# A change to a kernel

A Trainium2 kernel in raw Bass. Each change is traced through the code before it is run; then its result is given, and at the end why.

## The inputs

The reference program's inputs, by name, type and shape:

~~~text
x: float32 [4, 256, 256]
itok_B_1_2: int32 [4]
itok_B_17_1546: int32 [4]
_lenS: int32 [4]
L0_cond_W_down: float32 [3, 256, 128]
L0_cond_b_down: float32 [3, 128]
L0_cond_W_up: float32 [3, 128, 256]
L0_cond_b_up: float32 [3, 256]
L0_cond_gamma: float32 [3, 256]
L0_cond_beta: float32 [3, 256]
L1_cond_Wq: float32 [256, 256]
L1_cond_Wk: float32 [256, 256]
L1_cond_Wv: float32 [256, 256]
L1_cond_Wp: float32 [256, 256]
L1_cond_bp: float32 [256]
L1_cond_cW1: float32 [256, 1024]
L1_cond_cb1: float32 [1024]
L1_cond_cW2: float32 [1024, 256]
L1_cond_cb2: float32 [256]
L1_cond_mW1: float32 [512, 1024]
L1_cond_mb1: float32 [1024]
L1_cond_mW2: float32 [1024, 256]
L1_cond_mb2: float32 [256]
L2_cond_W_down: float32 [3, 256, 128]
L2_cond_b_down: float32 [3, 128]
L2_cond_W_up: float32 [3, 128, 256]
L2_cond_b_up: float32 [3, 256]
L2_cond_ln_w: float32 [3, 256]
L2_cond_ln_b: float32 [3, 256]
L3_cond_W_down: float32 [3, 256, 128]
L3_cond_b_down: float32 [3, 128]
L3_cond_W_up: float32 [3, 128, 256]
L3_cond_b_up: float32 [3, 256]
L3_cond_gamma: float32 [3, 256]
L3_cond_beta: float32 [3, 256]
~~~

## The kernel

This version passes the check below. Parts that the changes do not touch are left out, as marked.

~~~python
from contextlib import ExitStack
import concourse.bass as bass
from concourse import mybir
P = 128
F32 = mybir.dt.float32
F32R = mybir.dt.float32r
I32 = mybir.dt.int32
ALU = mybir.AluOpType
ACT = mybir.ActivationFunctionType
AX_X = mybir.AxisListType.X
B, S, V = 4, 256, 256
KF = V // P
TT = S // P
CB = 2
NC = B // CB
CT = CB * S
HT = 4 * V // P
E = 3
LN_EPS = 1e-5
HI, LO = 0, 1
PASSES = ((HI, HI), (HI, LO), (LO, HI))
PIECE = 512
RAW_SLOTS = 6
ADP_SLOTS = 4
HID_SLOTS = 3
RING = 6
LAYERS = (0, 2, 3)
BD = {0: 0, 2: 5, 3: 10}
GAMMA = {0: 1, 2: 6}
BETA = {0: 3, 2: 8}
EV = 11
CB1, MB1, BP, CB2, MB2 = 0, HT, 2 * HT, 2 * HT + KF, 2 * HT + 2 * KF
SV = 2 * HT + 3 * KF
def splitter(piece):
    kind, i = piece
    if kind == "x" or (kind == "adp" and i[0] == 0) or (kind == "mn" and i < 2):
        return "AV"
    return "P"
def order():
    o = []
    def split(kind, i):
        o.append(("W", (kind, i)))
    for b in range(2):
        split("x", b)
        split("adp", (0, b))
        o.append(("D", (0, b)))
    split("mn", 2)
    split("mn", 3)
    chain = [("D",), ("U",), ("N",), ("MN",), ("T",), ("Y",), ("S", "E", "V"), ("PT",), ("A",)]
    weights = iter(range(20))
    done = {("D", 0), ("D", 1)}
    for step in range(B + len(chain)):
        for k in reversed(range(len(chain))):
            b = step - k
            if not 0 <= b < B:
                continue
            for kind in chain[k]:
                if (kind, b) in done:
                    continue
                if kind == "MN":
                    if b < 2:
                        o.append(("MN", b))
                    continue
                if kind == "D":
                    split("x", b)
                    split("adp", (0, b))
                    if b == 2:
                        split("mn", 0)
                        split("mn", 1)
                o.append((kind, (0, b) if kind in "DUNT" else b))
        if step >= 1:
            for i in range(2 if step < 9 else 1):
                n = next(weights, None)
                if n is not None:
                    split("w", n)
    late = [("W", ("w", n)) for n in weights]
    adapters = [("W", ("adp", (l, b))) for c in range(NC) for b in range(CB * c, CB * c + CB) for l in (2, 3)]
    def tail(bs):
        seq = [("D", 2), ("U", 2), ("N", 2), ("T", 2), ("D", 3), ("U", 3), ("F", 3)]
        out = []
        for step in range(len(seq) + len(bs) - 1):
            for k in reversed(range(len(seq))):
                if 0 <= step - k < len(bs):
                    out.append((seq[k][0], (seq[k][1], bs[step - k])))
        return out
    for c in range(NC):
        fill = late + adapters[:4] if c == 0 else []
        work = tail(range(0, CB)) if c == 1 else []
        mlp = []
        for ht in range(HT):
            mlp.append([("H1", (c, ht))] + ([("CMS", (c, ht - 1))] if ht else []))
        mlp.append([("CMS", (c, HT - 1)), ("CE", c)])
        mlp.append([("H2A", (c, 0)), ("H2A", (c, 1)), ("H2A", (c, 2)), ("H2B", (c, 0))])
        for ht in range(1, HT):
            nxt = [("H2A", (c, ht + 2))] if ht + 2 < HT else []
            mlp.append([("H2B", (c, ht)), ("MOD", (c, ht - 1))] + nxt)
        mlp.append([("MOD", (c, HT - 1))] + [("ME", b) for b in range(CB * c, CB * c + CB)])
        per = -(-len(work) // (len(mlp) - 3)) if work else 0
        for i, group in enumerate(mlp):
            o.extend(group)
            for _ in range(2):
                if fill:
                    o.append(fill.pop(0))
            if i >= 1 and work:
                o.extend(work[:per])
                del work[:per]
            if c == 1 and 9 <= i and adapters[4:]:
                o.append(adapters.pop(4))
        o.extend(fill + work)
        if c == 0:
            adapters = adapters
    o.extend(adapters[4:])
    o.extend(tail(range(CB, B)))
    assert len(set(o)) == len(o)
    return o
def build(nc, roles, codes, xs, weights, adapters, expert_vecs, expert_rows, vecs, out):
    ORDER = order()
    PIECES = [(*i, splitter(i)) for kind, i in ORDER if kind == "W"]
    nth_of, seen = {}, {}
    for kind, i in ORDER:
        seen[kind] = seen.get(kind, 0) + 1
        nth_of[(kind, i)] = seen[kind]
    def nth(kind, i):
        return nth_of[(kind, i)]
    bank_of, before = {}, {}
    last, n = [None] * RING, 0
    for kind, i in ORDER:
        if kind in ("D", "U", "T", "MN", "Y", "V", "S", "PT", "A", "H1", "H2A"):
            bank_of[(kind, i)] = n % RING
            before[(kind, i)] = last[n % RING]
            last[n % RING] = (kind, i)
            n += 1
    def hid(phase, c, ht):
        return (c * 2 + phase) * HT + ht
    slot_of, split_count, prev_in_slot = {}, {}, {}
    users = [None] * RAW_SLOTS
    counts = {"AV": 0, "P": 0}
    for n, (kind, i, who) in enumerate(PIECES):
        slot_of[(kind, i)] = n % RAW_SLOTS
        prev_in_slot[(kind, i)] = users[n % RAW_SLOTS]
        users[n % RAW_SLOTS] = (kind, i)
    who_of = {(k, i): w for k, i, w in PIECES}
    for kind, i in ORDER:
# ... lines 144 to 146 left out
    use_of_slot = {}
    for n, (kind, i, _) in enumerate(PIECES):
        use_of_slot[(kind, i)] = n // RAW_SLOTS + 1
# ... lines 150 to 152 left out
    with ExitStack() as ctx:
        def sb(name, shape, dt=F32):
            return ctx.enter_context(nc.sbuf_tensor(name, shape, dt))
        def sem(name):
            return ctx.enter_context(nc.semaphore(name))
        raw = sb("raw", [P, RAW_SLOTS, PIECE])
# ... lines 159 to 162 left out
        adp = sb("adp", [P, 2, ADP_SLOTS, PIECE], F32R)
        mn = sb("mn", [P, 2, 2, KF, V], F32R)
        xin = sb("xin", [P, 2, 2, KF, S], F32R)
        xmid = sb("xmid", [P, 2, 2, KF, S], F32R)
        res = sb("res", [P, B, KF, S])
        qk = sb("qk", [P, 2, KF, S], F32R)
        vv = sb("vv", [P, 2, 2, TT, V], F32R)
        prob = sb("prob", [P, TT, S])
# ... lines 171 to 173 left out
        hidden_full = sb("hidden_full", [P, 2, CT])
# ... lines 175 to 177 left out
        yn = sb("yn", [P, 2, TT, V])
        full = sb("full", [P, KF, S])
        gb = sb("gb", [P, 2, 2, V])
        rows = sb("rows", [P, 2, 3, V], F32R)
        ones_row = sb("ones_row", [P, B, P], F32R)
        ident_r = sb("ident_r", [P, P], F32R)
        ident = ident_r[:, :].bitcast(F32)
        ev = sb("ev", [P, B, EV])
        sv = sb("sv", [P, SV])
# ... lines 187 to 202 left out
        ring = [ctx.enter_context(nc.psum_tensor(f"ring{i}", [P, 512], F32)) for i in range(RING)]
        acc = ctx.enter_context(nc.psum_tensor("acc", [P, KF, CT], F32))
        def bank(kind, i, two=2):
            return ring[bank_of[(kind, i)]][:, :].rearrange("p (a b) -> p a b", a=two)
        s_raw = [sem(f"raw_landed{i}") for i in range(RAW_SLOTS)]
        s_vec, s_code, s_rows = sem("vecs_landed"), sem("codes_landed"), sem("rows_landed")
        s_ev = sem("expert_vecs_landed")
        s_gb = [sem(f"gamma_beta_landed{i}") for i in range(2)]
        s_out = sem("out_landed")
        act_w, dve_w, pool_hi, pool_w = sem("act_W_hi"), sem("dve_W_lo"), sem("pool_W_hi"), sem("pool_W_lo")
        pool_zero, pool_const = sem("pool_zeros"), sem("pool_constants")
        dve_const, dve_rows, dve_link = sem("dve_constants"), sem("dve_rows"), sem("dve_link")
        pe = {k: sem(f"pe_{k}") for k in ("D", "U", "T", "MN", "Y", "V", "S", "PT", "A", "hidden", "hidden_used")}
        act = {k: sem(f"act_{k}") for k in ("D", "N", "T", "MN", "Y", "V", "E", "PT", "A", "hidden", "CE")}
# ... lines 217 to 220 left out
        def freed(step):
# ... lines 222 to 238 left out
            return [(act["hidden"], 2 * (m + 1))]
        def split_done(piece):
            return (dve_w if who_of[piece] == "AV" else pool_w), split_count[piece]
        def split_target(piece, part):
            kind, i = piece
            if kind == "x":
                return xin[:, part, i % 2, :, :].rearrange("p a b -> p (a b)")
            if kind == "adp":
                return adp[:, part, adp_slot[i], :]
            if kind == "mn":
                return w4[:, part, 2 * i:2 * i + 2, :].rearrange("p a b -> p (a b)")
            if i < 4:
                return w1[:, part, 2 * i:2 * i + 2, :, :].rearrange("p a b c -> p (a b c)")
            if i < 8:
                return w2[:, part, 2 * (i - 4):2 * (i - 4) + 2, :].rearrange("p a b -> p (a b)")
            if i < 16:
                return w3[:, part, i - 8, :, :].rearrange("p a b -> p (a b)")
            return w4[:, part, 2 * (i - 16):2 * (i - 16) + 2, :].rearrange("p a b -> p (a b)")
        def target_free(piece):
            kind, i = piece
            if kind == "x" and i >= 2:
                return [(pe["U"], nth("U", (0, i - 2)))]
            if kind == "adp" and adp_before[i]:
                return [(pe["U"], nth("U", adp_before[i]))]
            if kind == "w" and i >= 16:
                return [(pe["MN"], 2)]
            return []
        def layer_in(l, b, part):
            return (xmid if l == 3 else xin)[:, part, b % 2]
        def attn_of(b, part, kf):
            return attn[:, b // CB, part, kf, (b % CB) * S:(b % CB + 1) * S]
        def pair(kind, i, part):
            return {"MN": mn[:, part, i % 2], "Y": qk[:, part], "V": vv[:, part, i % 2],
                    "PT": probT[:, part]}[kind]
        def layer_out(l, b):
            return res[:, b] if l == 0 else full
        li = {l: n for n, l in enumerate(LAYERS)}
        block = ctx.enter_context(nc.Block())
        @block.sync
        def _(sp):
            role = [sp.value_load(roles[0:1, b:b + 1], min_val=0, max_val=E - 1) for b in range(B)]
            def load(kind, i):
                slot = slot_of[(kind, i)]
                if prev_in_slot[(kind, i)]:
                    sp.wait_ge(*split_done(prev_in_slot[(kind, i)]))
                if kind == "adp":
                    src = adapters[bass.ds(role[i[1]] + E * li[i[0]], 1), :, :].rearrange("o p n -> p (o n)")
                else:
                    src = weights[{"mn": 0, "w": 4}[kind] + i, :, :]
                sp.dma_start(raw[:, slot, :], src).then_inc(s_raw[slot], 16)
            def gamma_beta(b):
                if b >= 2:
                    sp.wait_ge(dve["F"], 2 * nth("F", (3, b - 2)))
                sp.dma_start(gb[:, b % 2, :, :].rearrange("p a v -> p (a v)"),
                             expert_rows[bass.ds(role[b], 1), 3 * V:5 * V].partition_broadcast(P)
                             .rearrange("p o n -> p (o n)")).then_inc(s_gb[b % 2], 16)
            for n, (kind, i, _) in enumerate(PIECES):
                if kind != "x":
                    load(kind, i)
                if n == 1:
                    for b in range(B):
                        sp.dma_start(ev[:, b, :], expert_vecs[bass.ds(role[b], 1), :, :]
                                     .rearrange("o p n -> p (o n)")).then_inc(s_ev, 16)
                    for b in range(B):
                        sp.dma_start(full[b:b + 1, :, :].rearrange("p a b -> p (a b)"),
                                     expert_rows[bass.ds(role[b], 1), 0:2 * V]).then_inc(s_rows, 16)
                        sp.dma_start(yn[b:b + 1, 0, 0, :],
                                     expert_rows[bass.ds(role[b], 1), 2 * V:3 * V]).then_inc(s_rows, 16)
                if n == 20:
                    gamma_beta(0)
                    gamma_beta(1)
            for kind, i in ORDER:
                if kind != "F":
                    continue
                b = i[1]
                for tt in range(TT):
                    sp.wait_ge(dve["F"], TT * (nth("F", i) - 1) + tt + 1)
                    sp.dma_start(out[b, tt * P:(tt + 1) * P, :], res[:, b, tt, :]).then_inc(s_out, 16)
                if b < 2:
                    gamma_beta(b + 2)
            sp.wait_ge(s_out, 16 * B * TT)
        @block.gpsimd
        def _(pool):
            link = [0]
            def step(ins):
                link[0] += 1
                ins.then_inc(pool_eps, 1)
                pool.wait_ge(pool_eps, link[0])
            eye = yn[:, 1, 0, 0:P]
            pool.memset(eye, 0.0).then_inc(pool_zero, 1)
            pool.memset(prob[:, :, :], 1.0).then_inc(pool_zero, 1)
            pool.memset(mhalf[:, :], -0.5).then_inc(pool_const, 1)
            pool.iota(feat_i[:, :], pattern=[[P, KF]], base=0, channel_multiplier=1).then_inc(pool_const, 1)
            pool.wait_ge(pool_zero, 2)
            pool.affine_select(out=eye, in_=eye, compare_op=ALU.not_equal, fill=1.0, base=0,
                               pattern=[[-1, P]], channel_multiplier=1).then_inc(pool_const, 1)
            for b in range(B):
                pool.affine_select(out=prob[:, b // 2, (b % 2) * P:(b % 2 + 1) * P],
                                   in_=prob[:, b // 2, (b % 2) * P:(b % 2 + 1) * P],
                                   compare_op=ALU.is_equal, fill=0.0, base=-b,
                                   pattern=[[0, P]], channel_multiplier=1).then_inc(pool_const, 1)
            for kind, i in ORDER:
                if kind == "W" and who_of[i] == "P":
                    slot = slot_of[i]
                    pool.wait_ge(s_raw[slot], 16 * use_of_slot[i])
                    for s, v in target_free(i):
                        pool.wait_ge(s, v)
                    pool.tensor_scalar(split_target(i, HI), raw[:, slot, :], 1.0, 0.0, ALU.mult, ALU.add)\
                        .then_inc(pool_hi, 1)
                    pool.wait_ge(pool_hi, split_count[i])
                    pool.tensor_tensor(split_target(i, LO), raw[:, slot, :], split_target(i, HI).bitcast(F32),
                                       ALU.subtract).then_inc(pool_w, 1)
                if kind == "U":
                    n = li[i[0]]
                    pool.wait_ge(dve["U"], nth("U", i))
                    pool.tensor_tensor(rstd[:, n, i[1], :], veps[:, n, i[1], :], mhalf[:, :], ALU.pow)\
                        .then_inc(pool_rstd, 1)
        @block.scalar
        def _(a):
            for b in range(B):
                slot = slot_of[("x", b)]
                if prev_in_slot[("x", b)]:
                    continue
                a.dma_start(raw[:, slot, :], xs[b, :, :]).then_inc(s_raw[slot], 16)
            a.dma_start(code_i[:, :], codes.partition_broadcast(P).rearrange("p o n -> p (o n)")).then_inc(s_code, 16)
            a.dma_start(sv[:, :], vecs).then_inc(s_vec, 16)
            late_x = [b for b in range(B) if prev_in_slot[("x", b)]]
            def gelu_pair(hi, whole, src, bias, done):
                a.activation(hi, src, ACT.Gelu, bias=bias).then_inc(done, 1)
                a.activation(whole, src, ACT.Gelu, bias=bias).then_inc(done, 1)
            for kind, i in ORDER:
                if kind == "W" and who_of[i] == "AV":
                    slot = slot_of[i]
                    a.wait_ge(s_raw[slot], 16 * use_of_slot[i])
                    for s, v in target_free(i):
                        a.wait_ge(s, v)
                    a.activation(split_target(i, HI), raw[:, slot, :], ACT.Copy).then_inc(act_w, 1)
                    for b in late_x:
                        if prev_in_slot[("x", b)] == i:
                            a.wait_ge(*split_done(i))
                            s2 = slot_of[("x", b)]
                            a.dma_start(raw[:, s2, :], xs[b, :, :]).then_inc(s_raw[s2], 16)
                elif kind == "D":
                    l, b = i
                    k = nth("D", i)
                    if k == 1:
                        a.wait_ge(s_ev, 16 * B)
# ... lines 386 to 463 left out
        def _(v):
            link = [0]
            def step(ins):
                link[0] += 1
                ins.then_inc(dve_link, 1)
                v.wait_ge(dve_link, link[0])
            v.wait_ge(pool_const, 3 + B)
            v.tensor_copy(ident_r[:, :], yn[:, 1, 0, 0:P]).then_inc(dve_rows, 1)
            v.tensor_copy(ones_row[:, :, :].rearrange("p b n -> p (b n)"),
                          prob[:, :, :].rearrange("p a b -> p (a b)")).then_inc(dve_const, 1)
            def bias_rows():
                v.memset(rows[:, :, :, :].bitcast(F32), 0.0).then_inc(dve_link, 1)
                link[0] += 1
                v.wait_ge(dve_link, link[0])
                v.wait_ge(s_rows, 32 * B)
                v.tensor_copy(rows[0:B, HI, 0:2, :], full[0:B, :, :]).then_inc(dve_link, 1)
                v.tensor_copy(rows[0:B, HI, 2, :], yn[0:B, 0, 0, :]).then_inc(dve_link, 1)
                link[0] += 2
                v.wait_ge(dve_link, link[0])
                step(v.tensor_tensor(rows[0:B, LO, 0:2, :], full[0:B, :, :], rows[0:B, HI, 0:2, :].bitcast(F32),
                                     ALU.subtract))
                v.tensor_tensor(rows[0:B, LO, 2, :], yn[0:B, 0, 0, :], rows[0:B, HI, 2, :].bitcast(F32),
                                ALU.subtract).then_inc(dve_rows, 1)
            def cms_biases():
                v.wait_ge(s_code, 16)
                v.wait_ge(s_vec, 16)
                step(v.tensor_copy(code_f[:, :], code_i[:, :]))
                step(v.tensor_copy(feat_f[:, :], feat_i[:, :]))
                for kf in range(KF):
                    step(v.tensor_scalar(cbias[:, kf, :], code_f[:, :], feat_f[:, kf:kf + 1],
                                         sv[:, CB2 + kf:CB2 + kf + 1], ALU.is_equal, ALU.add))
                    ins = v.tensor_scalar(rbias[:, kf, :], cbias[:, kf, :], sv[:, MB2 + kf:MB2 + kf + 1], None, ALU.add)
                    if kf == 0:
                        step(ins)
                ins.then_inc(dve_const, 1)
            for kind, i in ORDER:
                if kind == "W" and who_of[i] == "AV":
                    v.wait_ge(act_w, split_count[i])
                    v.tensor_tensor(split_target(i, LO), raw[:, slot_of[i], :], split_target(i, HI).bitcast(F32),
                                    ALU.subtract).then_inc(dve_w, 1)
                elif kind == "D":
                    k = nth("D", i)
                    if k == 1:
                        bias_rows()
                    v.wait_ge(act["D"], 2 * k)
                    v.tensor_tensor(act_h[:, k % 2, LO, :], act_full[:, :], act_h[:, k % 2, HI, :].bitcast(F32),
                                    ALU.subtract).then_inc(dve["D"], 1)
                elif kind == "U":
                    l, b = i
# ... lines 513 to 542 left out
                    v.tensor_copy(xmid[:, HI, b % 2], layer_out(l, b)[:, :, :]).then_inc(dve["T"], 1)
# ... lines 544 to 546 left out
                elif kind in ("MN", "Y", "V", "PT"):
                    v.wait_ge(act[kind], nth(kind, i))
                    v.tensor_tensor(pair(kind, i, LO), bank(kind, i), pair(kind, i, HI).bitcast(F32),
                                    ALU.subtract).then_inc(dve[kind], 1)
                elif kind == "S":
                    v.wait_ge(pe["S"], nth("S", i))
                    step(v.tensor_reduce(smax[:, i, :], bank("S", i), AX_X, ALU.max))
                    v.tensor_scalar(nmax[:, i, :], smax[:, i, :], -V ** -0.5, None, ALU.mult).then_inc(dve["max"], 1)
                elif kind == "E":
                    v.wait_ge(act["E"], TT * nth("E", i))
# ... lines 557 to 560 left out
                    if i == B - 1:
                        cms_biases()
# ... lines 563 to 565 left out
                        v.scalar_tensor_tensor(out=attn_of(i, LO, kf), in0=bank("A", i)[:, kf, :],
                                               scalar=sv[:, BP + kf:BP + kf + 1], in1=attn_of(i, HI, kf).bitcast(F32),
                                               op0=ALU.add, op1=ALU.subtract).then_inc(dve["A"], 1)
# ... lines 569 to 605 left out
                    v.tensor_scalar(res[:, i], res[:, i], 0.0, 1.0, ALU.max, ALU.min).then_inc(dve["ME"], 1)
# ... lines 607 to 609 left out
                elif kind == "F":
# ... lines 611 to 614 left out
                    v.wait_ge(s_gb[b % 2], 16 * (b // 2 + 1))
                    for tt in range(TT):
                        step(v.scalar_tensor_tensor(out=res[:, b, tt, :], in0=bank("U", i)[:, tt, :],
                                                    scalar=mv[:, n, b, tt, 0:1], in1=gb[:, b % 2, 0, :],
                                                    op0=ALU.subtract, op1=ALU.mult))
# ... lines 620 to 623 left out
        def _(t):
            def take(step):
                if before[step]:
                    for s, n in freed(before[step]):
                        t.wait_ge(s, n)
            def products(out, pairs):
                todo = [(lhs(p), rhs(q)) for lhs, rhs in pairs for p, q in PASSES]
                for n, (l, r) in enumerate(todo):
                    ins = t.matmul(out, l, r, start=(n == 0), stop=(n == len(todo) - 1))
                return ins
            for kind, i in ORDER:
# ... lines 635 to 649 left out
                elif kind == "U":
# ... lines 651 to 655 left out
                    for tt in range(TT):
                        o = bank("U", i)[:, tt, :]
                        t.matmul(o, ones_row[:, b, :], rows[:, HI, li[l], :], start=True, stop=False)
                        t.matmul(o, ones_row[:, b, :], rows[:, LO, li[l], :], start=False, stop=False)
# ... lines 660 to 773 left out
def kernel(**inputs):
# ... lines 775 to 779 left out
    def tiles(w):
        return w.reshape(w.shape[0] // P, P, w.shape[1]).transpose(1, 0, 2)
    def columns(*vecs):
        return np.concatenate([u.reshape(-1, P).T for u in vecs], axis=1)
    def cut(w):
        return w.reshape(P, -1, PIECE).transpose(1, 0, 2)
    def hidden_tiles(w):
        k, h = w.shape
        return w.reshape(k // P, P, h // P, P).transpose(1, 2, 0, 3).reshape(P, -1)
    weights = np.concatenate([
        np.stack([tiles(a["L1_cond_" + n].T if n != "Wp" else a["L1_cond_Wp"]).reshape(P, PIECE)
                  for n in ("Wq", "Wk", "Wv", "Wp")]),
        cut(hidden_tiles(a["L1_cond_cW1"])), cut(tiles(a["L1_cond_cW2"]).reshape(P, -1)),
        cut(hidden_tiles(a["L1_cond_mW1"])), cut(tiles(a["L1_cond_mW2"]).reshape(P, -1))])
    adapters = np.stack([
        np.concatenate([tiles(a[f"L{l}_cond_W_down"][e]).reshape(P, -1), a[f"L{l}_cond_W_up"][e]], axis=1)
        for l in LAYERS for e in range(E)])
    expert_vecs = np.stack([columns(
        a["L0_cond_b_down"][e], a["L0_cond_gamma"][e], a["L0_cond_beta"][e],
        a["L2_cond_b_down"][e], a["L2_cond_ln_w"][e], a["L2_cond_ln_b"][e],
        a["L3_cond_b_down"][e]) for e in range(E)])
    expert_rows = np.concatenate([a["L0_cond_b_up"], a["L2_cond_b_up"], a["L3_cond_b_up"],
                                  a["L3_cond_gamma"], a["L3_cond_beta"]], axis=1)
    vecs = columns(*(a["L1_cond_" + n] for n in ("cb1", "mb1", "bp", "cb2", "mb2")))
    xs = a["x"].transpose(0, 2, 1).reshape(B, KF, P, S).transpose(0, 2, 1, 3).reshape(B, P, KF * S)
    arrays = {
        "roles": a["itok_B_1_2"].reshape(1, B), "codes": a["itok_B_17_1546"].reshape(1, B),
        "xs": xs, "weights": weights, "adapters": adapters, "expert_vecs": expert_vecs,
# ... lines 808 to 810 left out
    args = [nc.dram_tensor(k, v.shape, mybir.dt.from_np(v.dtype), kind="ExternalInput").ap()
            for k, v in arrays.items()]
    out = nc.dram_tensor("out_x", out_shape, F32, kind="ExternalOutput").ap()
# ... lines 814 to 817 left out
~~~

## The check

Each version is built for the chip and then run in the instruction-level simulator with its race detector on. The run must end, and the outputs must be finite and agree with the reference within bounds. A version can fail by a data race, a semaphore race, a deadlock, NaN or inf, wrong values, a read of memory that it has not written, or a refusal by the build. The simulator fills memory that was never written with NaN and refuses most reads of bytes that still belong to an earlier tile. The race detector takes semaphore waits and drains, with what follows from them, as order. Queue order serves between TensorE's matmuls and transposes, except in the row-tile case below; on another engine it does not order a compute instruction's write after an earlier compute instruction's read, whatever the distance. It also counts as data races, when nothing orders them, two engines on one PSUM bank and 32-partition quadrant, reads included; two matmuls from different row tiles of one tiling mode into one bank and quadrant; and two Pool instructions in which different Q7 cores both read or both write the same 16 partitions, the cores being counted from each operand's start partition. A wait on an engine's compute instruction covers its earlier compute instructions. Most reads of SBUF or PSUM bytes last written under another tensor's name are refused, padding included.

## Change 1, to the kernel above

~~~diff
--- before.py
+++ after.py
@@ -18,6 +18,7 @@
 E = 3
 LN_EPS = 1e-5
 HI, LO = 0, 1
+LO_ROW = 32
 PASSES = ((HI, HI), (HI, LO), (LO, HI))
 PIECE = 512
 RAW_SLOTS = 6
@@ -33,87 +34,88 @@
 SV = 2 * HT + 3 * KF
 def splitter(piece):
     kind, i = piece
-    if kind == "x" or (kind == "adp" and i[0] == 0) or (kind == "mn" and i < 2):
+    if kind == "x" or (kind == "adp" and i[0] == 0) or (kind == "mn" and i >= 2):
         return "AV"
     return "P"
+def diagonals(chain, n):
+    for d in range(len(chain) + n - 1):
+        yield [(kind, d - k) for k in reversed(range(len(chain))) if 0 <= d - k < n for kind in chain[k]]
 def order():
     o = []
     def split(kind, i):
         o.append(("W", (kind, i)))
-    for b in range(2):
-        split("x", b)
-        split("adp", (0, b))
-        o.append(("D", (0, b)))
-    split("mn", 2)
-    split("mn", 3)
-    chain = [("D",), ("U",), ("N",), ("MN",), ("T",), ("Y",), ("S", "E", "V"), ("PT",), ("A",)]
+    split("mn", 0)
+    split("mn", 1)
+    split("x", 0)
+    split("adp", (0, 0))
+    split("x", 1)
+    o.append(("D", (0, 0)))
+    split("adp", (0, 1))
+    o.append(("ROWS", 0))
+    split("x", 2)
+    o.append(("D", (0, 1)))
     weights = iter(range(20))
-    done = {("D", 0), ("D", 1)}
-    for step in range(B + len(chain)):
-        for k in reversed(range(len(chain))):
-            b = step - k
-            if not 0 <= b < B:
-                continue
-            for kind in chain[k]:
-                if (kind, b) in done:
-                    continue
-                if kind == "MN":
-                    if b < 2:
-                        o.append(("MN", b))
-                    continue
-                if kind == "D":
-                    split("x", b)
-                    split("adp", (0, b))
-                    if b == 2:
-                        split("mn", 0)
-                        split("mn", 1)
-                o.append((kind, (0, b) if kind in "DUNT" else b))
-        if step >= 1:
-            for i in range(2 if step < 9 else 1):
-                n = next(weights, None)
-                if n is not None:
-                    split("w", n)
-    late = [("W", ("w", n)) for n in weights]
-    adapters = [("W", ("adp", (l, b))) for c in range(NC) for b in range(CB * c, CB * c + CB) for l in (2, 3)]
-    def tail(bs):
-        seq = [("D", 2), ("U", 2), ("N", 2), ("T", 2), ("D", 3), ("U", 3), ("F", 3)]
-        out = []
-        for step in range(len(seq) + len(bs) - 1):
-            for k in reversed(range(len(seq))):
-                if 0 <= step - k < len(bs):
-                    out.append((seq[k][0], (seq[k][1], bs[step - k])))
-        return out
+    for d, steps in enumerate(diagonals([("U",), ("N",), ("T",), ("Y",), ("S", "E", "V"), ("PT",), ("A",)], B)):
+        for kind, b in steps:
+            o.append((kind, (0, b) if kind in "UNT" else b))
+        if d == 0:
+            split("adp", (0, 2))
+            o.append(("D", (0, 2)))
+            split("x", 3)
+            split("mn", 2)
+            split("mn", 3)
+        if d == 1:
+            split("adp", (0, 3))
+            o.append(("D", (0, 3)))
+            o.append(("MN", 0))
+        if d == 2:
+            o.append(("MN", 1))
+        for _ in range(1 if d < 4 else 2):
+            split("w", next(weights))
+    o.append(("CB", 0))
+    later = [("W", ("w", n)) for n in weights] + [("W", ("adp", (l, b))) for b in range(CB) for l in (2, 3)]
+    last = [("W", ("adp", (l, b))) for b in range(CB, B) for l in (2, 3)]
+    def adapters(bs):
+        chain = [[("D", 2)], [("U", 2)], [("N", 2)], [("T", 2)], [("D", 3)], [("U", 3)], [("F", 3)]]
+        return [(kind, (l, bs[j])) for steps in diagonals(chain, len(bs)) for (kind, l), j in steps]
+    mlp = []
     for c in range(NC):
-        fill = late + adapters[:4] if c == 0 else []
-        work = tail(range(0, CB)) if c == 1 else []
-        mlp = []
+        ends = [("MOD", (c - 1, HT - 2)), ("MOD", (c - 1, HT - 1))] if c else []
         for ht in range(HT):
-            mlp.append([("H1", (c, ht))] + ([("CMS", (c, ht - 1))] if ht else []))
-        mlp.append([("CMS", (c, HT - 1)), ("CE", c)])
-        mlp.append([("H2A", (c, 0)), ("H2A", (c, 1)), ("H2A", (c, 2)), ("H2B", (c, 0))])
-        for ht in range(1, HT):
-            nxt = [("H2A", (c, ht + 2))] if ht + 2 < HT else []
-            mlp.append([("H2B", (c, ht)), ("MOD", (c, ht - 1))] + nxt)
-        mlp.append([("MOD", (c, HT - 1))] + [("ME", b) for b in range(CB * c, CB * c + CB)])
-        per = -(-len(work) // (len(mlp) - 3)) if work else 0
-        for i, group in enumerate(mlp):
-            o.extend(group)
-            for _ in range(2):
-                if fill:
-                    o.append(fill.pop(0))
-            if i >= 1 and work:
-                o.extend(work[:per])
-                del work[:per]
-            if c == 1 and 9 <= i and adapters[4:]:
-                o.append(adapters.pop(4))
-        o.extend(fill + work)
-        if c == 0:
-            adapters = adapters
-    o.extend(adapters[4:])
-    o.extend(tail(range(CB, B)))
+            use = [("CMS", (c, ht - 2))] if ht >= 2 else ends[ht:ht + 1]
+            mlp.append([("H1", (c, ht))] + use)
+            if c and ht == 1:
+                mlp[-1] += [("ME", b) for b in range(CB * (c - 1), CB * c)]
+        mlp.append([("H2A", (c, 0)), ("CMS", (c, HT - 2))])
+        mlp.append([("H2A", (c, 1)), ("CMS", (c, HT - 1)), ("CE", c)])
+        mlp.append([("H2A", (c, 2)), ("H2A", (c, 3))])
+        for ht in range(HT):
+            mlp.append([("H2B", (c, ht))])
+            if ht >= 2:
+                mlp[-1].append(("MOD", (c, ht - 2)))
+            if 1 <= ht and ht + 3 < HT:
+                mlp[-1].append(("H2A", (c, ht + 3)))
+    mlp.append([("MOD", (NC - 1, HT - 2))])
+    mlp.append([("MOD", (NC - 1, HT - 1))] + [("ME", b) for b in range(CB * (NC - 1), B)])
+    work = adapters(range(CB))
+    first = len(mlp) // 2 + 1
+    for n, group in enumerate(mlp):
+        o.extend(group)
+        if n > first and work:
+            left = len(mlp) - n
+            k = -(-len(work) // left)
+            o.extend(work[:k])
+            del work[:k]
+        for _ in range(2):
+            if later:
+                o.append(later.pop(0))
+        if n > first + 6 and last:
+            o.append(last.pop(0))
+    o.extend(later + work + last)
+    o.extend(adapters(range(CB, B)))
     assert len(set(o)) == len(o)
     return o
-def build(nc, roles, codes, xs, weights, adapters, expert_vecs, expert_rows, vecs, out):
+def build(nc, roles, codes, xs, weights, adapters0, adapters, expert_rows, vecs, out):
     ORDER = order()
     PIECES = [(*i, splitter(i)) for kind, i in ORDER if kind == "W"]
     nth_of, seen = {}, {}
@@ -132,21 +134,28 @@
             n += 1
     def hid(phase, c, ht):
         return (c * 2 + phase) * HT + ht
-    slot_of, split_count, prev_in_slot = {}, {}, {}
-    users = [None] * RAW_SLOTS
+    place_of, place_before, landing = {}, {}, {}
+    users, n = {}, 0
+    for kind, i, who in PIECES:
+        if kind == "x":
+            place = ("res", i)
+        elif kind == "mn" and i >= 2:
+            place = ("gb", i - 2)
+        else:
+            place = ("raw", n % RAW_SLOTS)
+            n += 1
+        place_of[(kind, i)] = place
+        before_it = users.setdefault(place, [])
+        place_before[(kind, i)] = before_it[-1] if before_it else None
+        before_it.append((kind, i))
+        landing[(kind, i)] = 16 * len(before_it)
     counts = {"AV": 0, "P": 0}
-    for n, (kind, i, who) in enumerate(PIECES):
-        slot_of[(kind, i)] = n % RAW_SLOTS
-        prev_in_slot[(kind, i)] = users[n % RAW_SLOTS]
-        users[n % RAW_SLOTS] = (kind, i)
+    split_count = {}
     who_of = {(k, i): w for k, i, w in PIECES}
     for kind, i in ORDER:
         if kind == "W":
             counts[who_of[i]] += 1
             split_count[i] = counts[who_of[i]]
-    use_of_slot = {}
-    for n, (kind, i, _) in enumerate(PIECES):
-        use_of_slot[(kind, i)] = n // RAW_SLOTS + 1
     adp_pieces = [i for k, i, _ in PIECES if k == "adp"]
     adp_slot = {i: n % ADP_SLOTS for n, i in enumerate(adp_pieces)}
     adp_before = {i: (adp_pieces[n - ADP_SLOTS] if n >= ADP_SLOTS else None) for n, i in enumerate(adp_pieces)}
@@ -155,7 +164,7 @@
             return ctx.enter_context(nc.sbuf_tensor(name, shape, dt))
         def sem(name):
             return ctx.enter_context(nc.semaphore(name))
-        raw = sb("raw", [P, RAW_SLOTS, PIECE])
+        raw = sb("raw", [P, RAW_SLOTS, PIECE + EV])
         w1 = sb("w1", [P, 2, HT, KF, P], F32R)
         w2 = sb("w2", [P, 2, HT, V], F32R)
         w3 = sb("w3", [P, 2, HT, 2 * KF, P], F32R)
@@ -178,7 +187,7 @@
         yn = sb("yn", [P, 2, TT, V])
         full = sb("full", [P, KF, S])
         gb = sb("gb", [P, 2, 2, V])
-        rows = sb("rows", [P, 2, 3, V], F32R)
+        rows = sb("rows", [P, 3, V], F32R)
         ones_row = sb("ones_row", [P, B, P], F32R)
         ident_r = sb("ident_r", [P, P], F32R)
         ident = ident_r[:, :].bitcast(F32)
@@ -206,7 +215,7 @@
             return ring[bank_of[(kind, i)]][:, :].rearrange("p (a b) -> p a b", a=two)
         s_raw = [sem(f"raw_landed{i}") for i in range(RAW_SLOTS)]
         s_vec, s_code, s_rows = sem("vecs_landed"), sem("codes_landed"), sem("rows_landed")
-        s_ev = sem("expert_vecs_landed")
+        s_x = [sem(f"x_landed{b}") for b in range(B)]
         s_gb = [sem(f"gamma_beta_landed{i}") for i in range(2)]
         s_out = sem("out_landed")
         act_w, dve_w, pool_hi, pool_w = sem("act_W_hi"), sem("dve_W_lo"), sem("pool_W_hi"), sem("pool_W_lo")
@@ -239,6 +248,16 @@
             return [(act["hidden"], 2 * (m + 1))]
         def split_done(piece):
             return (dve_w if who_of[piece] == "AV" else pool_w), split_count[piece]
+        def source(piece):
+            where, n = place_of[piece]
+            if where == "res":
+                return res[:, n].rearrange("p a b -> p (a b)")
+            if where == "gb":
+                return gb[:, n].rearrange("p a b -> p (a b)")
+            return raw[:, n, 0:PIECE]
+        def landed(piece):
+            where, n = place_of[piece]
+            return {"res": s_x, "gb": s_gb, "raw": s_raw}[where][n], landing[piece]
         def split_target(piece, part):
             kind, i = piece
             if kind == "x":
@@ -276,35 +295,45 @@
         block = ctx.enter_context(nc.Block())
         @block.sync
         def _(sp):
-            role = [sp.value_load(roles[0:1, b:b + 1], min_val=0, max_val=E - 1) for b in range(B)]
+            role = {}
             def load(kind, i):
-                slot = slot_of[(kind, i)]
-                if prev_in_slot[(kind, i)]:
-                    sp.wait_ge(*split_done(prev_in_slot[(kind, i)]))
+                piece = (kind, i)
+                if place_before[piece]:
+                    sp.wait_ge(*split_done(place_before[piece]))
                 if kind == "adp":
-                    src = adapters[bass.ds(role[i[1]] + E * li[i[0]], 1), :, :].rearrange("o p n -> p (o n)")
+                    l, b = i
+                    if b not in role:
+                        role[b] = sp.value_load(roles[0:1, b:b + 1], min_val=0, max_val=E - 1)
+                    if l == 0:
+                        dst = raw[:, place_of[piece][1], :]
+                        src = adapters0[bass.ds(role[b], 1), :, :].rearrange("o p n -> p (o n)")
+                    else:
+                        dst = source(piece)
+                        src = adapters[bass.ds(role[b] + E * (li[l] - 1), 1), :, :].rearrange("o p n -> p (o n)")
                 else:
+                    dst = source(piece)
                     src = weights[{"mn": 0, "w": 4}[kind] + i, :, :]
-                sp.dma_start(raw[:, slot, :], src).then_inc(s_raw[slot], 16)
+                s, _ = landed(piece)
+                sp.dma_start(dst, src).then_inc(s, 16)
             def gamma_beta(b):
                 if b >= 2:
                     sp.wait_ge(dve["F"], 2 * nth("F", (3, b - 2)))
+                else:
+                    sp.wait_ge(*split_done(("mn", 2 + b)))
                 sp.dma_start(gb[:, b % 2, :, :].rearrange("p a v -> p (a v)"),
                              expert_rows[bass.ds(role[b], 1), 3 * V:5 * V].partition_broadcast(P)
                              .rearrange("p o n -> p (o n)")).then_inc(s_gb[b % 2], 16)
-            for n, (kind, i, _) in enumerate(PIECES):
-                if kind != "x":
-                    load(kind, i)
-                if n == 1:
+            loads = [(kind, i) for kind, i, _ in PIECES if kind != "x"]
+            for piece in sorted(loads, key=lambda q: 0 if q in (("adp", (0, 0)), ("adp", (0, 1))) else 1):
+                if piece[0] == "mn" and piece[1] < 2:
+                    continue
+                load(*piece)
+                if piece == ("adp", (0, 2)):
+                    role[3] = sp.value_load(roles[0:1, 3:4], min_val=0, max_val=E - 1)
                     for b in range(B):
-                        sp.dma_start(ev[:, b, :], expert_vecs[bass.ds(role[b], 1), :, :]
-                                     .rearrange("o p n -> p (o n)")).then_inc(s_ev, 16)
-                    for b in range(B):
-                        sp.dma_start(full[b:b + 1, :, :].rearrange("p a b -> p (a b)"),
-                                     expert_rows[bass.ds(role[b], 1), 0:2 * V]).then_inc(s_rows, 16)
-                        sp.dma_start(yn[b:b + 1, 0, 0, :],
-                                     expert_rows[bass.ds(role[b], 1), 2 * V:3 * V]).then_inc(s_rows, 16)
-                if n == 20:
+                        sp.dma_start(hidden_full[b:b + 1, :, :].rearrange("p a b -> p (a b)")[:, 0:3 * V],
+                                     expert_rows[bass.ds(role[b], 1), 0:3 * V]).then_inc(s_rows, 16)
+                if piece == ("w", 16):
                     gamma_beta(0)
                     gamma_beta(1)
             for kind, i in ORDER:
@@ -326,27 +355,28 @@
                 pool.wait_ge(pool_eps, link[0])
             eye = yn[:, 1, 0, 0:P]
             pool.memset(eye, 0.0).then_inc(pool_zero, 1)
-            pool.memset(prob[:, :, :], 1.0).then_inc(pool_zero, 1)
+            pool.memset(prob[:, :, :], 0.0).then_inc(pool_zero, 1)
             pool.memset(mhalf[:, :], -0.5).then_inc(pool_const, 1)
             pool.iota(feat_i[:, :], pattern=[[P, KF]], base=0, channel_multiplier=1).then_inc(pool_const, 1)
             pool.wait_ge(pool_zero, 2)
             pool.affine_select(out=eye, in_=eye, compare_op=ALU.not_equal, fill=1.0, base=0,
                                pattern=[[-1, P]], channel_multiplier=1).then_inc(pool_const, 1)
             for b in range(B):
-                pool.affine_select(out=prob[:, b // 2, (b % 2) * P:(b % 2 + 1) * P],
-                                   in_=prob[:, b // 2, (b % 2) * P:(b % 2 + 1) * P],
-                                   compare_op=ALU.is_equal, fill=0.0, base=-b,
-                                   pattern=[[0, P]], channel_multiplier=1).then_inc(pool_const, 1)
+                part = prob[:, b // 2, (b % 2) * P:(b % 2 + 1) * P]
+                for n, row in enumerate((b, LO_ROW + b)):
+                    pool.wait_ge(pool_zero, 2 + n * (b + 1))
+                    pool.affine_select(out=part, in_=part, compare_op=ALU.not_equal, fill=1.0, base=-row,
+                                       pattern=[[0, P]], channel_multiplier=1)\
+                        .then_inc(pool_zero if n == 0 else pool_const, 1)
             for kind, i in ORDER:
                 if kind == "W" and who_of[i] == "P":
-                    slot = slot_of[i]
-                    pool.wait_ge(s_raw[slot], 16 * use_of_slot[i])
+                    pool.wait_ge(*landed(i))
                     for s, v in target_free(i):
                         pool.wait_ge(s, v)
-                    pool.tensor_scalar(split_target(i, HI), raw[:, slot, :], 1.0, 0.0, ALU.mult, ALU.add)\
+                    pool.tensor_scalar(split_target(i, HI), source(i), 1.0, 0.0, ALU.mult, ALU.add)\
                         .then_inc(pool_hi, 1)
                     pool.wait_ge(pool_hi, split_count[i])
-                    pool.tensor_tensor(split_target(i, LO), raw[:, slot, :], split_target(i, HI).bitcast(F32),
+                    pool.tensor_tensor(split_target(i, LO), source(i), split_target(i, HI).bitcast(F32),
                                        ALU.subtract).then_inc(pool_w, 1)
                 if kind == "U":
                     n = li[i[0]]
@@ -355,34 +385,29 @@
                         .then_inc(pool_rstd, 1)
         @block.scalar
         def _(a):
-            for b in range(B):
-                slot = slot_of[("x", b)]
-                if prev_in_slot[("x", b)]:
-                    continue
-                a.dma_start(raw[:, slot, :], xs[b, :, :]).then_inc(s_raw[slot], 16)
+            def load_x(b):
+                a.dma_start(res[:, b].rearrange("p a b -> p (a b)"), xs[b, :, :]).then_inc(s_x[b], 16)
+            load_x(0)
+            load_x(1)
+            for i in range(2):
+                s, _ = landed(("mn", i))
+                a.dma_start(source(("mn", i)), weights[i, :, :]).then_inc(s, 16)
+            load_x(2)
+            load_x(3)
+            a.dma_start(sv[:, :], vecs).then_inc(s_vec, 16)
             a.dma_start(code_i[:, :], codes.partition_broadcast(P).rearrange("p o n -> p (o n)")).then_inc(s_code, 16)
-            a.dma_start(sv[:, :], vecs).then_inc(s_vec, 16)
-            late_x = [b for b in range(B) if prev_in_slot[("x", b)]]
             def gelu_pair(hi, whole, src, bias, done):
                 a.activation(hi, src, ACT.Gelu, bias=bias).then_inc(done, 1)
                 a.activation(whole, src, ACT.Gelu, bias=bias).then_inc(done, 1)
             for kind, i in ORDER:
                 if kind == "W" and who_of[i] == "AV":
-                    slot = slot_of[i]
-                    a.wait_ge(s_raw[slot], 16 * use_of_slot[i])
+                    a.wait_ge(*landed(i))
                     for s, v in target_free(i):
                         a.wait_ge(s, v)
-                    a.activation(split_target(i, HI), raw[:, slot, :], ACT.Copy).then_inc(act_w, 1)
-                    for b in late_x:
-                        if prev_in_slot[("x", b)] == i:
-                            a.wait_ge(*split_done(i))
-                            s2 = slot_of[("x", b)]
-                            a.dma_start(raw[:, s2, :], xs[b, :, :]).then_inc(s_raw[s2], 16)
+                    a.activation(split_target(i, HI), source(i), ACT.Copy).then_inc(act_w, 1)
                 elif kind == "D":
                     l, b = i
                     k = nth("D", i)
-                    if k == 1:
-                        a.wait_ge(s_ev, 16 * B)
                     a.wait_ge(pe["D"], k)
                     if k >= 2:
                         a.wait_ge(dve["D"], k - 1)
@@ -472,18 +497,13 @@
             v.tensor_copy(ones_row[:, :, :].rearrange("p b n -> p (b n)"),
                           prob[:, :, :].rearrange("p a b -> p (a b)")).then_inc(dve_const, 1)
             def bias_rows():
-                v.memset(rows[:, :, :, :].bitcast(F32), 0.0).then_inc(dve_link, 1)
-                link[0] += 1
-                v.wait_ge(dve_link, link[0])
-                v.wait_ge(s_rows, 32 * B)
-                v.tensor_copy(rows[0:B, HI, 0:2, :], full[0:B, :, :]).then_inc(dve_link, 1)
-                v.tensor_copy(rows[0:B, HI, 2, :], yn[0:B, 0, 0, :]).then_inc(dve_link, 1)
-                link[0] += 2
-                v.wait_ge(dve_link, link[0])
-                step(v.tensor_tensor(rows[0:B, LO, 0:2, :], full[0:B, :, :], rows[0:B, HI, 0:2, :].bitcast(F32),
-                                     ALU.subtract))
-                v.tensor_tensor(rows[0:B, LO, 2, :], yn[0:B, 0, 0, :], rows[0:B, HI, 2, :].bitcast(F32),
-                                ALU.subtract).then_inc(dve_rows, 1)
+                step(v.memset(rows[:, :, :].bitcast(F32), 0.0))
+                v.wait_ge(s_rows, 16 * B)
+                landed_rows = hidden_full[0:B, :, :].rearrange("p a b -> p (a b)")[:, 0:3 * V]
+                flat = rows[:, :, :].rearrange("p l n -> p (l n)")
+                step(v.tensor_copy(flat[0:B, :], landed_rows))
+                v.tensor_tensor(flat[LO_ROW:LO_ROW + B, :], landed_rows, flat[0:B, :].bitcast(F32), ALU.subtract)\
+                    .then_inc(dve_rows, 1)
             def cms_biases():
                 v.wait_ge(s_code, 16)
                 v.wait_ge(s_vec, 16)
@@ -499,12 +519,12 @@
             for kind, i in ORDER:
                 if kind == "W" and who_of[i] == "AV":
                     v.wait_ge(act_w, split_count[i])
-                    v.tensor_tensor(split_target(i, LO), raw[:, slot_of[i], :], split_target(i, HI).bitcast(F32),
+                    if i[0] == "adp":
+                        step(v.tensor_copy(ev[:, i[1][1], :], raw[:, place_of[i][1], PIECE:PIECE + EV]))
+                    v.tensor_tensor(split_target(i, LO), source(i), split_target(i, HI).bitcast(F32),
                                     ALU.subtract).then_inc(dve_w, 1)
                 elif kind == "D":
                     k = nth("D", i)
-                    if k == 1:
-                        bias_rows()
                     v.wait_ge(act["D"], 2 * k)
                     v.tensor_tensor(act_h[:, k % 2, LO, :], act_full[:, :], act_h[:, k % 2, HI, :].bitcast(F32),
                                     ALU.subtract).then_inc(dve["D"], 1)
@@ -548,6 +568,10 @@
                     v.wait_ge(act[kind], nth(kind, i))
                     v.tensor_tensor(pair(kind, i, LO), bank(kind, i), pair(kind, i, HI).bitcast(F32),
                                     ALU.subtract).then_inc(dve[kind], 1)
+                elif kind == "ROWS":
+                    bias_rows()
+                elif kind == "CB":
+                    cms_biases()
                 elif kind == "S":
                     v.wait_ge(pe["S"], nth("S", i))
                     step(v.tensor_reduce(smax[:, i, :], bank("S", i), AX_X, ALU.max))
@@ -558,8 +582,6 @@
                     for tt in range(TT):
                         v.tensor_scalar(prob[:, tt, :], prob[:, tt, :], rsum[:, i, tt:tt + 1], None, ALU.mult)\
                             .then_inc(dve["E"], 1)
-                    if i == B - 1:
-                        cms_biases()
                 elif kind == "A":
                     v.wait_ge(act["A"], KF * nth("A", i))
                     for kf in range(KF):
@@ -655,8 +677,7 @@
                         t.wait_ge(dve_const, 1)
                     for tt in range(TT):
                         o = bank("U", i)[:, tt, :]
-                        t.matmul(o, ones_row[:, b, :], rows[:, HI, li[l], :], start=True, stop=False)
-                        t.matmul(o, ones_row[:, b, :], rows[:, LO, li[l], :], start=False, stop=False)
+                        t.matmul(o, ones_row[:, b, :], rows[:, li[l], :], start=True, stop=False)
                         for p in (HI, LO):
                             for kf in range(KF):
                                 t.matmul(o[:, kf * P:(kf + 1) * P], layer_in(l, b, p)[:, kf, tt * P:(tt + 1) * P],
@@ -794,17 +815,17 @@
     adapters = np.stack([
         np.concatenate([tiles(a[f"L{l}_cond_W_down"][e]).reshape(P, -1), a[f"L{l}_cond_W_up"][e]], axis=1)
         for l in LAYERS for e in range(E)])
-    expert_vecs = np.stack([columns(
+    adapters0 = np.stack([np.concatenate([adapters[e], columns(
         a["L0_cond_b_down"][e], a["L0_cond_gamma"][e], a["L0_cond_beta"][e],
         a["L2_cond_b_down"][e], a["L2_cond_ln_w"][e], a["L2_cond_ln_b"][e],
-        a["L3_cond_b_down"][e]) for e in range(E)])
+        a["L3_cond_b_down"][e])], axis=1) for e in range(E)])
     expert_rows = np.concatenate([a["L0_cond_b_up"], a["L2_cond_b_up"], a["L3_cond_b_up"],
                                   a["L3_cond_gamma"], a["L3_cond_beta"]], axis=1)
     vecs = columns(*(a["L1_cond_" + n] for n in ("cb1", "mb1", "bp", "cb2", "mb2")))
     xs = a["x"].transpose(0, 2, 1).reshape(B, KF, P, S).transpose(0, 2, 1, 3).reshape(B, P, KF * S)
     arrays = {
         "roles": a["itok_B_1_2"].reshape(1, B), "codes": a["itok_B_17_1546"].reshape(1, B),
-        "xs": xs, "weights": weights, "adapters": adapters, "expert_vecs": expert_vecs,
+        "xs": xs, "weights": weights, "adapters0": adapters0, "adapters": adapters[E:],
         "expert_rows": expert_rows, "vecs": vecs}
     arrays = {f"in_{k}": np.ascontiguousarray(v) for k, v in arrays.items()}
     nc = bacc.Bacc("TRN2", target_bir_lowering=False, num_devices=1, dynamic_dma_scratch_size=1024)
~~~

### Trace

1. Hunks in order.
- `LO_ROW = 32` is new.
- `splitter`: mn 0,1 go to Pool, mn 2,3 to ACT+DVE. `order()` is rewritten, with new steps ROWS and CB.
- Signature: `adapters0` replaces `expert_vecs`.
- `place_of`, `place_before`, `landing` replace the slot tables: x lands in `res`, mn 2,3 in `gb`, the rest in `raw`.
- `raw` is widened by EV; `rows` loses its HI/LO dimension.
- `s_ev` goes and `s_x[b]` comes; `source` and `landed` are added.
- SP: lazy roles, new load order, rows landed in `hidden_full`, `gamma_beta` waits for the mn splits.
- Pool: `prob` starts at zero, two selects per b; splits use `source`/`landed`.
- ACT: loads x, mn 0,1, `sv` and codes; splits use `landed`; the `s_ev` wait goes.
- DVE: `bias_rows`, the `ev` copy, ROWS and CB branches.
- PE: one bias matmul instead of two. Host: `adapters0`.

2. Placement by hand. PIECES begin mn0, mn1, x0, adp(0,0), x1, adp(0,1), x2, adp(0,2), x3, mn2, mn3, w0, adp(0,3). Raw slots: mn0 0, mn1 1, adp(0,0) 2, adp(0,1) 3, adp(0,2) 4, w0 5, adp(0,3) 0. SP issues adp(0,0), adp(0,1), adp(0,2), then the four rows DMAs, with no wait. Adp(0,3) waits for mn0's Pool split, `pool_w` 1, which depends only on ACT's starting DMA. Its landing value is 32 on `s_raw[0]`, matching mn0's 16 before it. Raw accounting closes.

3. Does the early x2 split deadlock? ACT at x2 waits `pe["U"]` for U(0,0), value 1. Before it ACT has done x0, adp(0,0), x1, D(0,0), adp(0,1). PE's D(0,1) needs x1 and adp(0,1), both earlier. U(0,0) needs D(0,0)'s pair and the rows. DVE reaches ROWS before x2, and its DMAs are already issued. The ring gives D(0,0) 0, D(0,1) 1, U(0,0) 2, so no bank is reused. For x3, ACT waits U(0,1), value 2; D(0,1) is already past on ACT and DVE, and U(0,1) takes fresh bank 4. No cycle on the printed lines.

4. Pool constants. `pool_zero` reaches 2 from the memsets. For b=0 the first select raises it to 3 and the second waits 2+1=3; for b=3 the second waits 6, reached by that b's first select. `pool_const` gets 3 plus one per b, 7, matching `v.wait_ge(pool_const, 3 + B)`. Each select starts at partition 0, so the cores keep their partitions. `not_equal` with fill 1.0 puts ones in rows b and 32+b.

5. Bias rows. `rows` is memset whole and waited. The four DMAs give `s_rows` 64, and `16 * B` is 64. HI lands on partitions 0..3. The subtract writes 32..35 while both inputs start at partition 0, so the two-input quadrant warning does not apply. The single matmul sums HI and LO through the ones at b and 32+b. 3V is 768 elements inside `hidden_full`'s 1024. Its later gelu use follows H1, which PE issues after U has consumed `dve_rows`. It closes.

6. `ev`: could ACT read it before DVE writes it? DVE copies `raw[:, slot, PIECE:PIECE + EV]`, waits through `step`, then does the LO split incrementing `dve_w`. The adp(0,b) DMA fills all 523 columns. ACT reads at D after `pe["D"]`, and PE's D needs that adapter's split; PE's own wait line is left out, but `split_done` names `dve_w`, incremented after the copy. Nothing printed contradicts this.

7. x in `res`: `s_x[b]` has one user each, landing 16. `res[:, b]` becomes layer 0's output at T, downstream of U, which needs both halves of the split. The reads precede the overwrite.

8. mn 2,3 in `gb`. For mn2, `place = ("gb", 0)` and `landing` is 16; `landed` returns `s_gb[0]`, 16. SP does `sp.dma_start(dst, src).then_inc(s, 16)` on `s_gb[0]`. ACT waits 16, and DVE follows through `act_w`. Mn3 does the same on `s_gb[1]`. Are the later loads of `gb` guarded against overwriting? `sp.wait_ge(*split_done(("mn", 2 + b)))` orders `gamma_beta(0)` after both reads. The write side closes.

9. Does the reader of gamma and beta still wait far enough? Increments on `s_gb[0]`: mn2 to 16, `gamma_beta(0)` to 32, `gamma_beta(2)` to 48. The F branch, untouched by the diff, has `v.wait_ge(s_gb[b % 2], 16 * (b // 2 + 1))`. For b=0 it waits 16, already supplied by mn2. For b=2 it waits 32, supplied by `gamma_beta(0)`. Semaphore 1 gives the same for b=1 and b=3. Each wait is one load short.

10. Does another chain order `gamma_beta(0)` before F(3,0)? Its DMA is issued after w16's load and its increment is on `s_gb[0]`. DVE then reads `gb[:, b % 2, 0, :]` as `in1`, behind a wait on `s_gb[0]` that counts only mn2's load. For b=2 it is tighter: `gamma_beta(2)` is issued only after F(3,0), on a `dve["F"]` wait, and F(3,2) consults a value reached long before. In time the first load may well have landed, but the detector judges by waits.

11. Could it count as a semaphore race instead? `gamma_beta(0)`'s increments come after mn2 landed and was split, so 16 is always mn2's. The wait is well defined but names the wrong load; the fault is the uncovered access to `gb`.

12. Remaining places. CB calls `cms_biases` once, and `dve_const` still ends at 2. The four roles are loaded before the rows DMAs. `adapters[E:]` matches `E * (li[l] - 1)`: l=2 gives 0, l=3 gives E. `raw` grows 264 bytes and `rows` shrinks by 3 KiB, so space is no concern. For c=1, ME of chunk 0 stands after H1(1,1), before CMS(1,0), so `acc` is read before reuse in the order; PE's wait for it is left out. `freed` is partly left out, so ring release cannot be traced fully.

13. Weighing: the splits, constants, rows and `ev` hold on the printed lines. The certain fault, on every schedule, is the unraised wait in F: `gb[:, 0]` is read by VectorE at F(3,2) while `gamma_beta(2)`'s DMA write has no order with it. The forecast is a data race on `gb`, met first at F(3,0).

Verdict before the run: it fails with a data race (chance of passing: 4 in 100).

### Result

The version deadlocked.

~~~text
DeadlockException: Deadlock detected!
simulate(): machine quiescent with 14 timeline(s) still parked — deadlock:
  Core 0: PE waits for ACT, ACT waits for PE.
  Core 0: PE is stuck at I-2351 (EventSemaphore, just before kernel.py:654): act_hidden (Sem145) is 54 and must be >= 56. ACT I-799 (Activation, kernel.py:400) would add 1, but comes 4 instructions after I-793, where ACT is stuck; 9 more instructions would add to it.
  Core 0: ACT is stuck at I-793 (EventSemaphore, just before kernel.py:400): pe_D (Sem125) is 7 and must be >= 8. PE I-2357 (Matmult, kernel.py:654) would add 1, but come
~~~

## Trying a fix

PE, before D number 8, needs `act_hidden` 56 and sees 54; ACT, at that D, needs `pe_D` 8 and sees 7; the message is cut at "but come". D number 8 is D(3,1). The new `order()` puts it in group 32. Ring picks from H2A(1,3): D(3,0), T(2,1), H2A(1,4), U(3,0), H2A(1,5), D(3,1), the sixth, hence H2A(1,3)'s bank. 56 is 2*(27+1), and hid(1,1,3) is 27; its gelu likely follows H2B(1,3), in group 33. PE thus waits on its own later work. `first = len(mlp) // 2 + 1` set this off. Work must start one group later, so D(3,1) follows H2B(1,3); moving `first` also keeps the last adapter splits in step. Separately, step 9's short F wait needs one load more.

~~~diff
--- before.py
+++ after.py
@@ -99,5 +99,5 @@
     mlp.append([("MOD", (NC - 1, HT - 1))] + [("ME", b) for b in range(CB * (NC - 1), B)])
     work = adapters(range(CB))
-    first = len(mlp) // 2 + 1
+    first = len(mlp) // 2 + 2
     for n, group in enumerate(mlp):
         o.extend(group)
@@ -635,5 +635,5 @@
                     k = nth("F", i)
                     v.wait_ge(pool_rstd, nth("U", i))
-                    v.wait_ge(s_gb[b % 2], 16 * (b // 2 + 1))
+                    v.wait_ge(s_gb[b % 2], 16 * (b // 2 + 2))
                     for tt in range(TT):
                         step(v.scalar_tensor_tensor(out=res[:, b, tt, :], in0=bank("U", i)[:, tt, :],
~~~

D(3,1) then takes D(3,0)'s bank; D(3,0), T(2,1), U(3,0) and H2A(1,6) take banks of H2A(1,0) to H2A(1,3), each after its H2B. The 14 work steps still fit, one per group 23 to 36, and the tail's banks are free. F waits 32, then 48, matching the `gb` loads. The risk is a left-out wait or a race in the unreached tail; passing is likelier than not. Chance of passing: 77 in 100.

The patched version passed the check.

The pass bears out the bank cycle and the delayed work start; the patched version was not run on a chip. It cures the deadlock by order alone: the adapter work starts, and ends, one group later. That H2B finishes in H2A's bank, and that the gelu follows it, rests on left-out lines; the message itself shows that ACT's next increment of `act_hidden` comes after its wait at D number 8. The F hunk follows from the counts, untested alone. `n % RING` still has no check against the next reordering.

## Why change 1 failed

Each engine follows ORDER, so a bank may not be retaken before its holder's last step. `n % RING` ignores how long that is: "H2B" is not among the taking kinds, so it finishes in H2A's bank. In the earlier order three takes, U(3,0), H2A(1,4) and D(3,1), stood between H2A(1,3) and H2B(1,3), fewer than the six banks.

The second rule is that a wait on a shared semaphore has to count the loads of earlier users. Before the change `gb` had no mn load, so `16 * (b // 2 + 1)` named the right one.

A chip would hang too: an unsatisfiable set of semaphore waits is a hang cause in the Trainium skill's page on debugging hangs.

The trace in hindsight. Step 12 is where it stopped short: "`freed` is partly left out, so ring release cannot be traced fully". Step 3 had tested only the first bank takes, and step 13's forecast of a data race met first at F(3,0) was false, as was the verdict drawn from it: the run deadlocked at D(3,1), before that step. The printed tuple without H2B, `n % RING`, the final line of `freed` and `mlp[-1].append(("H2A", (c, ht + 3)))` were enough to raise the suspicion. With `mlp` of 40 groups and `first` 21, one adapter step follows each group from 22 to 35, which is the count to make.

Steps 9 and 10 name a second fault that the counts support. It stayed unreached, since F(3,0) follows D(3,1) in ORDER. The patched version waits for 32 and 48 there; no run had the short wait alone, so how it would be reported is not shown.

To carry over. When a change reorders steps or lengthens lookahead over a round-robin ring of buffers, count the takes between each holder and its last use, including uses under another step name. As many takes as there are buffers before that use closes a cycle when the taking engine must itself still issue that use, or something that the use waits for.
